# A change to a kernel

A Trainium2 kernel in raw Bass. Each change is traced through the code before it is run; then its result is given, and at the end why.

## The inputs

From the reference program:

~~~python
kernel_name = 'mk_early_fusion_d1_tok_img1024_r4_c20d71'
~~~

The reference program's inputs, by name, type and shape:

~~~text
x: float32 [64, 3, 112, 112]
txt: float32 [64, 32, 256]
L0_tok_W1: float32 [768, 256]
L0_tok_b1: float32 [256]
L0_tok_W2: float32 [256, 256]
L0_tok_b2: float32 [256]
L0_attn_w_attn: float32 [768, 256]
L0_attn_w_proj: float32 [256, 256]
L0_ffn_ln1_w: float32 [256]
L0_ffn_ln1_b: float32 [256]
L0_ffn_ln2_w: float32 [256]
L0_ffn_ln2_b: float32 [256]
L0_ffn_attn_gate_w: float32 [256, 8]
L0_ffn_q_w: float32 [8, 256, 128]
L0_ffn_q_b: float32 [8, 128]
L0_ffn_k_w: float32 [256, 128]
L0_ffn_k_b: float32 [128]
L0_ffn_v_w: float32 [256, 128]
L0_ffn_v_b: float32 [128]
L0_ffn_o_w: float32 [8, 128, 256]
L0_ffn_o_b: float32 [8, 256]
L0_ffn_rel_table: float32 [129, 128]
L0_ffn_ff_gate_w: float32 [256, 16]
L0_ffn_ff_w1: float32 [16, 256, 128]
L0_ffn_ff_b1: float32 [16, 128]
L0_ffn_ff_w2: float32 [16, 128, 256]
L0_ffn_ff_b2: float32 [16, 256]
~~~

## The kernel

This version passes the check below. Parts that the changes do not touch are left out, as marked.

~~~python
from contextlib import ExitStack
from itertools import islice
import concourse.bass as bass
from concourse import mybir
F32 = mybir.dt.float32
BF16 = mybir.dt.bfloat16
ALU = mybir.AluOpType
ACT = mybir.ActivationFunctionType
AX = mybir.AxisListType
NSEQ, NPATCH, NTEXT = 64, 49, 32
T = NPATCH + NTEXT
D = 256
DC = D // 128
PATCH = 3 * 16 * 16
PC = PATCH // 128
NB = 4
G = NSEQ // NB
GT = NB * T
GP = NB * NPATCH
NT = 3
# ... lines 21 to 37 stand in the diff
        self.sem, self.per = handle, per
    def at(self, g, n):
        return g * self.per + n
def build(nc, A, out):
    ctx = ExitStack()
    with ctx:
        def sb(name, shape, dt=F32):
            return ctx.enter_context(nc.sbuf_tensor(name, shape, dt))
        def bank(name):
            return ctx.enter_context(nc.psum_tensor(name, [128, 512], F32))
        def signal(name, per=1):
            return Signal(ctx.enter_context(nc.semaphore(name)), per)
# ... lines 50 to 54 left out
        wqkv = sb("wqkv", [128, DC, 3 * D])
# ... lines 56 to 69 left out
        ff_w1 = sb("ff_w1", [128, DC, EF, FH])
        ff_b1 = sb("ff_b1", [128, EF])
# ... lines 72 to 80 stand in the diff
        pre_t = sb("pre_t", [128, DC, GP])
# ... lines 82 to 89 left out
        normed = sb("normed", [TT, NT, D])
        h_new = sb("h_new", [TT, NT, D])
# ... lines 92 to 106 stand in the diff
        lg2 = sb("lg2", [TT, NT * EF])
        chosen = sb("chosen", [TT, NT * EF])
# ... lines 109 to 112 left out
        gsum = sb("gsum", [TT, NB])
# ... lines 114 to 128 stand in the diff
        ghi = sb("ghi", [TT, NT, EF], BF16)
# ... lines 130 to 136 stand in the diff
        g2Tb = sb("g2Tb", [3 * EF, GT], BF16)
        relu_t = sb("relu_t", [128, 2, GT])
# ... lines 139 to 141 left out
        pa = [bank(f"pa{i}") for i in range(4)]
# ... lines 143 to 149 stand in the diff
        pool_const = signal("pool_const")
# ... lines 151 to 157 stand in the diff
        htok_ps = signal("htok_ps", 2)
# ... lines 159 to 165 stand in the diff
        proj_ps = signal("proj_ps", 2)
        xnT_ps = signal("xnT_ps", 2)
        qe_ps = signal("qe_ps", EA)
        k2_ps = signal("k2_ps")
# ... lines 170 to 176 stand in the diff
        xn2T_ps = signal("xn2T_ps", 2)
# ... lines 178 to 183 left out
        hT_act = signal("hT_act", DC)
# ... lines 185 to 191 stand in the diff
        qe_act = signal("qe_act", EA)
        k2_act = signal("k2_act")
        g1T_act = signal("g1T_act")
        gexp_act = signal("gexp_act", 2)
        sr_act = signal("sr_act", 2 * NB)
        s2_exp = signal("s2_exp", NB)
        p2T_act = signal("p2T_act", 2 * NB)
# ... lines 199 to 203 left out
        a_step = signal("a_step", 0)
        h1_dve = signal("h1_dve", DC)
        hres_dve = signal("hres_dve", 2)
# ... lines 207 to 214 stand in the diff
        lg_dve = signal("lg_dve", 2)
        less_dve = signal("less_dve", 2)
        gates1_dve = signal("gates1_dve")
        sr_dve = signal("sr_dve", 2 * NB)
        s2_max = signal("s2_max", NB)
        p2_dve = signal("p2_dve", NB)
        ctx_dve = signal("ctx_dve", NB)
        moa_dve = signal("moa_dve", 2)
        gparts_dve = signal("gparts_dve")
# ... lines 224 to 230 stand in the diff
        EARLY = [(tok_w1, "tok_w1"), (tok_w2, "tok_w2"), (tok_b1, "tok_b1"), (tok_b2, "tok_b2"), (ident, "ident"),
                 (wqkv, "wqkv"), (head_of, "head_of"), (alibi, "alibi"), (wproj, "wproj")]
# ... lines 233 to 242 stand in the diff
                body(g, True, True)
            body(G - 1, True, False)
        block = ctx.enter_context(nc.Block())
        @block.sync
        def _(sp):
            sp.sem_inc(out_free.sem, 16)
            for t, name in EARLY[:1]:
                sp.dma_start(t[:], A[name]).then_inc(w_early.sem, 16)
# ... lines 251 to 255 left out
            for t, name in LATE:
                sp.dma_start(t[:], A[name]).then_inc(w_late.sem, 16)
            sp.dma_start(moa_vb[:, :], A["moa_vb"].broadcast_to((T, HD))).then_inc(w_late.sem, 16)
            for i in range(3):
                sp.dma_start(ff_b2[i * EF:(i + 1) * EF, :], A["ff_b2"]).then_inc(w_late.sem, 16)
            def body(g, do_b, do_next):
                if do_next:
                    sp.wait_ge(u_ps.sem, u_ps.at(g, DC))
                    sp.dma_start(xT[:, :, :], A["x"][g + 1]).then_inc(x_in.sem, 16)
# ... lines 265 to 284 stand in the diff
            def transpose_tiles(source, banks):
# ... lines 286 to 324 left out
            def values(g):
                for b in (2, 3, 0, 1):
# ... lines 327 to 343 stand in the diff
                                pe.wait_ge(xn2T_act.sem, xn2T_act.at(gb, 2))
                                pe.wait_ge(g2T_act.sem, g2T_act.at(gb, 1))
                            if e:
                                pe.wait_ge(hid_dve.sem, hid_dve.at(gb, e))
                            mm(p_gate[:, 0:GT], sel[:, e, :], g2Tb[:, :], start=True, stop=True)
                            if e:
                                pe.wait_ge(relu_act.sem, relu_act.at(gb, e))
                            for c in range(DC):
# ... lines 352 to 357 stand in the diff
                                mm(p_acc[m][:, 0:GT], ff_w2[:, e, m * 128:(m + 1) * 128], hid[:, e % 2, :],
# ... lines 359 to 363 left out
                def gates_transposed(gb):
                    pe.wait_ge(gparts_dve.sem, gparts_dve.at(gb, 1))
# ... lines 366 to 369 left out
                def b_end():
                    if not do_b:
                        return
                    pe.wait_ge(acc_act.sem, acc_act.at(gb, DC))
                    for t in range(NT):
                        dst = (p_up, p_up, p_gate)[t][0:TT, (t % 2) * D:(t % 2 + 1) * D]
                        for m in range(DC):
                            last = nc.tensor.transpose(dst[:, m * 128:(m + 1) * 128],
                                                       moeT[:, m, t * TT:(t + 1) * TT], ident[:, :])
# ... lines 379 to 428 stand in the diff
                s1_scores(0)
                fill(1)
# ... lines 431 to 438 stand in the diff
                    fill(1)
                pe.wait_ge(y1_dve.sem, y1_dve.at(g, NB))
# ... lines 441 to 475 left out
                for e in range(EA):
# ... lines 477 to 483 left out
                    elif e >= 4:
                        pe.wait_ge(qe_act.sem, qe_act.at(g, e - 3))
                    for c in range(DC):
# ... lines 487 to 538 stand in the diff
                    p2_transposes(b)
                    fill(1)
                    ctx_product(b)
                if do_next:
                    pe.wait_ge(p2T_act.sem, p2T_act.at(g, 2 * NB))
# ... lines 544 to 550 stand in the diff
                        mm(dst, ctxT[:, e, t * TT:(t + 1) * TT], moa_ow[:, e, :], start=(e == 0), stop=False)
# ... lines 552 to 582 left out
                else:
                    gb = g
                    left = iter(UNITS)
# ... lines 586 to 598 left out
        def _(act):
            A_ = nc.scalar.activation
# ... lines 601 to 605 left out
            def embedded(g):
                for m in range(DC):
                    act.wait_ge(emb_ps.sem, emb_ps.at(g, m + 1))
                    A_(hT[:, m, :, 0:NPATCH], pa[m][:, 0:GP].rearrange("p (b t) -> p b t", b=NB), ACT.Identity,
                       bias=tok_b2[:, m:m + 1], scale=0.5).then_inc(hT_act.sem, 1)
            def normed_tokens(g):
                for m in range(DC):
                    act.wait_ge(nT_ps.sem, nT_ps.at(g, m + 1))
                    A_(nT[:, m, :], pa[m][:, 0:GT], ACT.Copy).then_inc(nT_act.sem, 1)
            def queries1(g):
                act.wait_ge(qk_ps.sem, qk_ps.at(g, 1))
                A_(q1, pa[3][:, 0:GT], ACT.Copy).then_inc(qk_act.sem, 1)
# ... lines 618 to 624 stand in the diff
                for c in range(DC):
                    act.wait_ge(qk_ps.sem, qk_ps.at(g, DC + c + 1))
# ... lines 627 to 633 stand in the diff
                left = iter(UNITS if do_b else [])
                gb = g - 1
                def fill(n):
                    nonlocal left, gb
                    for kind, e in islice(left, n):
                        if kind == "up":
                            act.wait_ge(up_ps.sem, up_ps.at(gb, e + 1))
                            A_(relu_t[:, e % 2, :], p_up[:, 0:GT], ACT.Relu, bias=ff_b1[:, e:e + 1]).then_inc(relu_act.sem, 1)
                def b_end():
                    if do_b:
                        for m in range(DC):
                            act.wait_ge(acc_ps.sem, acc_ps.at(gb, m + 1))
                            A_(moeT[:, m, :], p_acc[m][:, 0:GT], ACT.Copy).then_inc(acc_act.sem, 1)
                def store():
                    if do_b:
# ... lines 649 to 663 stand in the diff
                    A_(g2T[:, :], p_acc[1][0:3 * EF, 0:GT], ACT.Copy)
                    A_(g2Tb[:, :], p_acc[1][0:3 * EF, 0:GT], ACT.Copy).then_inc(g2T_act.sem, 1)
                if do_b:
                    gates2_out()
                fill(1)
# ... lines 669 to 676 stand in the diff
                for m in range(DC):
                    act.wait_ge(yT_ps.sem, yT_ps.at(g, m + 1))
                    A_(yT[:, m, :], pa[m][:, 0:GT], ACT.Copy).then_inc(yT_act.sem, 1)
                fill(1)
                fill(FILL_LN)
                for m in range(DC):
# ... lines 683 to 685 left out
                    A_(nT[:, m, :], pa[m][:, 0:GT], ACT.Identity, scale=ln1[:, 0, m:m + 1],
                       bias=ln1[:, 1, m:m + 1]).then_inc(xnT_act.sem, 1)
                fill(1)
                act.wait_ge(k2_ps.sem, k2_ps.at(g, 1))
                A_(krel[:, :, 0:T], pa[1][:, 0:GT].rearrange("p (b t) -> p b t", b=NB), ACT.Identity,
# ... lines 691 to 711 stand in the diff
                       ACT.Copy).then_inc(ctx_act.sem, 1)
                s2_out(0)
# ... lines 714 to 724 stand in the diff
                    fill(1)
# ... lines 726 to 738 left out
                for m in range(DC):
                    act.wait_ge(xn2T_ps.sem, xn2T_ps.at(g, m + 1))
                    A_(xn2T[:, m, :], (p_up, p_gate)[m][:, 0:GT], ACT.Identity, scale=ln2[:, 0, m:m + 1],
                       bias=ln2[:, 1, m:m + 1]).then_inc(xn2T_act.sem, 1)
# ... lines 743 to 751 left out
                else:
                    gb = g
                    left = iter(UNITS)
# ... lines 755 to 770 left out
        def _(pool):
            nc.gpsimd.memset(neg_half[:, :], -0.5).then_inc(pool_const.sem, 1)
            nc.gpsimd.memset(two[:, :, :], BIG).then_inc(pool_const.sem, 1)
            nc.gpsimd.memset(v_aug[:, :, :, HD1:HD1 + 1], 1.0).then_inc(pool_const.sem, 1)
            def power(g, n):
                pool.wait_ge(var_dve.sem, var_dve.at(g, n))
# ... lines 777 to 803 stand in the diff
                    s2_less_max(b)
# ... lines 805 to 815 left out
        def _(dve):
# ... lines 817 to 820 left out
            def step(g, ins):
                steps[0] += 1
                ins.then_inc(a_step.sem, 1)
                dve.wait_ge(a_step.sem, g * BODY_STEPS + steps[0])
# ... lines 825 to 853 left out
            def body(g, do_b, do_next):
                steps[0] = FIRST_STEPS
                left = iter(UNITS if do_b else [])
                gb = g - 1
# ... lines 858 to 900 left out
# ... lines 901 to 920 stand in the diff
                s1_bias(0)
                fill(1)
                s1_bias(1)
# ... lines 924 to 931 left out
                if not do_b:
                    dve.wait_ge(w_late.sem, W_LATE)
                    V.tensor_scalar(moa_qb[:, :], moa_qb[:, :], HD ** -0.5, None, ALU.mult)
                    for b in range(NB):
# ... lines 936 to 942 stand in the diff
                dve.wait_ge(proj_ps.sem, proj_ps.at(g, 2))
                V.tensor_tensor(h_res[:, 2, :], h_new[:, 2, :], pa[3][0:TT, 0:D], ALU.add).then_inc(res_dve.sem, 1)
                dve.wait_ge(res_dve.sem, res_dve.at(g, 2))
                if do_b:
                    dve.wait_ge(out_free.sem, out_free.at(gb, 16))
# ... lines 948 to 953 left out
                V.tensor_copy(lg[0:T, 0:NB * EA], pa[0][0:T, 0:NB * EA]).then_inc(lg_dve.sem, 1)
                dve.wait_ge(v2_ps.sem, v2_ps.at(g, 1))
                V.tensor_tensor(v2[:, :, :], pa[2][0:T, :].rearrange("p (b d) -> p b d", b=NB),
# ... lines 957 to 976 stand in the diff
                                  pa[3][:, 0:4 * T].rearrange("p (e t) -> p e t", e=4)).then_inc(ctx_dve.sem, 1)
                gates_of(T, NB, EA, 1, gates1[:, :, :], gates1_dve, lambda: s2_out(0))
                dve.wait_ge(gates1_dve.sem, gates1_dve.at(g, 1))
# ... lines 980 to 1024 left out
                else:
                    gb = g
                    left = iter(UNITS)
# ... lines 1028 to 1035 left out
def kernel(x, txt, L0_tok_W1, L0_tok_b1, L0_tok_W2, L0_tok_b2, L0_attn_w_attn, L0_attn_w_proj, L0_ffn_ln1_w,
# ... lines 1037 to 1042 left out
    def rows(a, *shape):
# ... lines 1044 to 1068 left out
    q, k = np.arange(T)[:, None], np.arange(T)[None, :]
# ... lines 1070 to 1081 stand in the diff
    A = {name: nc.dram_tensor(name + "_in", a.shape, F32, kind="ExternalInput").ap() for name, a in arrays.items()}
# ... lines 1083 to 1087 left out
~~~

## The check

Each version is built for the chip and then run in the instruction-level simulator with its race detector on. The run must end, and the outputs must be finite and agree with the reference within bounds. A version can fail by a data race, a semaphore race, a deadlock, NaN or inf, wrong values, a read of memory that it has not written, or a refusal by the build. The simulator fills memory that was never written with NaN and refuses most reads of bytes that still belong to an earlier tile.

## Change 1, to the kernel above

~~~diff
--- before.py
+++ after.py
@@ -21,17 +21,21 @@
 TT = GT // NT
 NH, HD1 = 16, 16
 HC = 128 // HD1
-HR = NH // 4
 EA, HD = 8, 128
 MAXP = 64
 NREL = 2 * MAXP + 1
 RW = 2 * T - 1
 KW = T + RW
 EF, FH = 16, 128
+PT = 108
+NP = HC * T // PT
 EPS = 1e-5
 BIG = 1e30
 FIRST_STEPS, BODY_STEPS = 2, 41
+GATES_AT = 2
 FILL_LN, FILL_S2 = 7, 2
+PIECES = [(e, q, (e * T + q) // PT, (e * T + q) % PT, min(T - q, PT - (e * T + q) % PT))
+          for e in range(EA // 2) for q in range(T) if q == 0 or (e * T + q) % PT == 0]
 UNITS = [("up", 0)] + [u for e in range(1, EF) for u in (("up", e), ("down", e - 1))] + [("down", EF - 1)]
 class Signal:
     def __init__(self, handle, per):
@@ -72,9 +76,10 @@
         ff_w2 = sb("ff_w2", [128, EF, D])
         ff_b2 = sb("ff_b2", [3 * EF, D])
         ident = sb("ident", [128, 128])
-        alibi = sb("alibi", [T, NH * T])
+        alibi = sb("alibi", [PT, DC, NP * T])
         head_of = sb("head_of", [128, HC])
         sel = sb("sel", [3 * EF, EF, FH], BF16)
+        expert_of = sb("expert_of", [3 * EF, EF])
         neg_half = sb("neg_half", [TT, NT])
         xT = sb("xT", [128, PC, GP])
         tanh_t = sb("tanh_t", [128, DC, GP])
@@ -92,15 +97,17 @@
         normed1 = sb("normed1", [TT, NT, D])
         nT = sb("nT", [128, DC, GT])
         v_aug = sb("v_aug", [T, NB, NH, HD1 + 1])
-        s1 = sb("s1", [T, 2, NH, T])
-        s1max = sb("s1max", [T, 2, NH])
-        p1T = sb("p1T", [T, NH, T])
+        scores_room = sb("scores_room", [PT, NB * NP * T])
+        s1 = scores_room[:].rearrange("p (s c i t) -> p s c i t", s=2, c=DC, i=NP)
+        s1max = sb("s1max", [PT, 2, DC, NP])
+        p1T = sb("p1T", [T, NH * T])
         y_rec = sb("y_rec", [T, NH])
         yT = sb("yT", [128, DC, GT])
         src = sb("src", [TT, NT, D])
-        qeT = sb("qeT", [128, EA, GT])
-        kT = qeT[:, 0:DC, :]
-        q1 = qeT[:, DC, :]
+        qeT = sb("qeT", [128, NB, EA * T])
+        qe_flat = qeT[:].rearrange("p b e -> p (b e)")
+        kT = qe_flat[:, 0:DC * GT].rearrange("p (c t) -> p c t", c=DC)
+        q1 = qe_flat[:, DC * GT:(DC + 1) * GT]
         krel = sb("krel", [128, NB, KW])
         v2 = sb("v2", [T, NB, HD])
         lg = sb("lg", [TT, NT * EF])
@@ -114,15 +121,17 @@
         grec = sb("grec", [TT, NB])
         gates1 = sb("gates1", [T, NB, EA])
         gates1T = sb("gates1T", [EA, GT])
-        sr_q8 = sb("sr", [128, NB, EA, KW])
-        sr = sr_q8[0:T]
-        q8 = sr_q8[:].rearrange("p b e t -> p (b e t)")[:, 0:DC * HC * GT].rearrange("p (c h t) -> p c h t", c=DC, h=HC)
-        relb = s1[:, :].rearrange("p s (b e) t -> p (s b) e t", e=EA)
-        s2max = sb("s2max", [T, NB, EA])
-        s2sum = sb("s2sum", [T, NB, EA])
-        s2rec = sb("s2rec", [T, NB, EA])
-        s2fac = sb("s2fac", [T, NB, EA])
-        p2T = p1T[:, 0:EA, :]
+        sr_q8 = sb("sr", [128, NB, NP, KW])
+        sr = sr_q8[0:PT]
+        q8 = sr_q8[:].rearrange("p b e t -> p (b e t)")[:, 0:DC * HC * GT].rearrange("p (c b h) -> p c b h", c=DC, b=NB)
+        relb = scores_room[:].rearrange("p (b i t) -> p b i t", b=NB, i=NP)
+        gate_rows = sb("gate_rows", [NB * NP, PT])
+        gate_pairs = sb("gate_pairs", [PT, NB, NP])
+        s2max = sb("s2max", [PT, NB, NP])
+        s2sum = sb("s2sum", [PT, NB, NP])
+        s2rec = sb("s2rec", [PT, NB, NP])
+        s2fac = sb("s2fac", [PT, NB, NP])
+        p2T = p1T[:, 0:EA * T]
         ctxT = sb("ctxT", [128, EA, GT])
         moa_x = sb("moa_x", [TT, NT, D])
         gates2 = sb("gates2", [TT, NT, EF])
@@ -130,7 +139,6 @@
         gmid = sb("gmid", [TT, NT, EF], BF16)
         gparts = sb("gparts", [TT, NT, 3, EF])
         y1 = ctxT[0:T].rearrange("p e t -> p (e t)")[:, 0:NB * D].rearrange("p (b d) -> p b d", b=NB)
-        sel32 = sr_q8[0:3 * EF].rearrange("p b e t -> p (b e t)")[:, DC * HC * GT:DC * HC * GT + EF * FH]
         base = sb("base", [TT, NT, D])
         xn2T = sb("xn2T", [128, DC, GT])
         g2T = sb("g2T", [3 * EF, GT])
@@ -143,7 +151,8 @@
         p_up = bank("p_up")
         p_gate = bank("p_gate")
         p_acc = [bank(f"p_acc{i}") for i in range(2)]
-        rel_dram = nc.dram_tensor("rel_scratch", [NB, T, EA, RW], F32, kind="Internal")
+        rel_dram = nc.dram_tensor("rel_scratch", [NB, EA * T, RW], F32, kind="Internal")
+        gate_dram = nc.dram_tensor("gate_scratch", [NB, EA, T], F32, kind="Internal")
         w_early = signal("w_early")
         w_late = signal("w_late")
         const_done = signal("const_done")
@@ -151,7 +160,9 @@
         x_in = signal("x_in", 16)
         txt_in = signal("txt_in", 16 * DC)
         rel_out = [signal(f"rel_out{b}", 16) for b in range(NB)]
-        relb_in = [signal(f"relb_in{b}", 16) for b in range(NB)]
+        relb_in = [signal(f"relb_in{b}", 16 * len(PIECES)) for b in range(NB)]
+        gates_out = signal("gates_out", 16)
+        gates_in = signal("gates_in", 16)
         out_free = signal("out_free", 16)
         u_ps = signal("u_ps", DC)
         emb_ps = signal("emb_ps", DC)
@@ -159,7 +170,7 @@
         nT_ps = signal("nT_ps", 2)
         qk_ps = signal("qk_ps", 4)
         v_ps = signal("v_ps", NB // 2)
-        s1_ps = signal("s1_ps", 4 * NB)
+        s1_ps = signal("s1_ps", DC * NB)
         p1T_ps = signal("p1T_ps", 3 * NB)
         y1_ps = signal("y1_ps", NB)
         yT_ps = signal("yT_ps", DC)
@@ -170,7 +181,8 @@
         v2_ps = signal("v2_ps")
         lg1_ps = signal("lg1_ps")
         g1T_ps = signal("g1T_ps")
-        sr_ps = signal("sr_ps", 4 * NB)
+        gp_ps = signal("gp_ps")
+        sr_ps = signal("sr_ps", 3 * NB)
         p2T_ps = signal("p2T_ps", 2 * NB)
         ctx_ps = signal("ctx_ps", 2 * NB)
         moa_ps = signal("moa_ps", 2)
@@ -185,7 +197,7 @@
         nT_act = signal("nT_act", 2)
         qk_act = signal("qk_act", 4)
         v_act = signal("v_act", NB // 2)
-        s1_exp = signal("s1_exp", 2 * NB)
+        s1_exp = signal("s1_exp", DC * NB)
         p1T_act = signal("p1T_act", 3 * NB)
         yT_act = signal("yT_act", DC)
         xnT_act = signal("xnT_act", 2)
@@ -207,8 +219,8 @@
         var_dve = signal("var_dve", 4)
         norm1_dve = signal("norm1_dve")
         norm_dve = signal("norm_dve", 2)
-        s1_max = signal("s1_max", 2 * NB)
-        s1_add = signal("s1_add", 4 * NB)
+        s1_max = signal("s1_max", DC * NB)
+        s1_add = signal("s1_add", DC * NB)
         y1_dve = signal("y1_dve", NB)
         res_dve = signal("res_dve", 2)
         v2_dve = signal("v2_dve")
@@ -224,7 +236,7 @@
         hid_dve = signal("hid_dve", EF)
         out_dve = signal("out_dve", 2)
         rstd_pool = signal("rstd_pool", 4)
-        s1_sub = signal("s1_sub", 2 * NB)
+        s1_sub = signal("s1_sub", DC * NB)
         s2_add = signal("s2_add", NB)
         s2_sub = signal("s2_sub", NB)
         q8_pool = signal("q8_pool")
@@ -233,10 +245,8 @@
         LATE = [(ln1, "ln1"), (ln2, "ln2"), (moa_gw, "moa_gw"), (moa_qw, "moa_qw"), (moa_qb, "moa_qb"),
                 (moa_kw, "moa_kw"), (moa_kb, "moa_kb"), (moa_vw, "moa_vw"), (moa_ow, "moa_ow"),
                 (moa_ob, "moa_ob"), (rel, "rel"), (ff_gw, "ff_gw"), (ff_w1, "ff_w1"),
-                (ff_b1, "ff_b1"), (ff_w2, "ff_w2"), (sel32, "sel32")]
+                (ff_b1, "ff_b1"), (ff_w2, "ff_w2"), (expert_of, "expert_of")]
         W_EARLY, W_LATE = 16 * len(EARLY), 16 * (len(LATE) + 4)
-        def s1_order(b):
-            return (1, 2, 0, 3) if b == 0 else (0, 1, 2, 3)
         def loop(engine, body):
             body(0, False, True)
             with engine.Fori(1, G - 1) as g:
@@ -265,20 +275,34 @@
                     sp.wait_ge(htok_ps.sem, htok_ps.at(g, 2))
                     for c in range(DC):
                         sp.dma_start(hT[:, c, :, NPATCH:T], A["txt"][g + 1, :, c]).then_inc(txt_in.sem, 16)
-                for b in range(NB + 1):
-                    if b < NB:
-                        sp.wait_ge(sr_act.sem, sr_act.at(g, 2 * b + 2))
-                        sp.wait_ge(sr_dve.sem, sr_dve.at(g, 2 * b + 2))
-                        sp.dma_start(rel_dram.ap()[b], sr[:, b, :, T:KW]).then_inc(rel_out[b].sem, 16)
-                    if b:
-                        skewed = bass.AP(tensor=rel_dram, offset=(b - 1) * T * EA * RW + T - 1,
-                                         ap=[[EA * RW - 1, T], [RW, EA], [1, T]])
-                        sp.wait_ge(rel_out[b - 1].sem, rel_out[b - 1].at(g, 16))
-                        sp.dma_start(relb[:, b - 1], skewed).then_inc(relb_in[b - 1].sem, 16)
+                def rel_back(b):
+                    sp.wait_ge(rel_out[b].sem, rel_out[b].at(g, 16))
+                    for e, q, tile, row, rows in PIECES:
+                        skewed = bass.AP(tensor=rel_dram, offset=(b * EA * T + e * T + q) * RW + T - 1 - q,
+                                         ap=[[RW - 1, rows], [EA // 2 * T * RW, 2], [1, T]])
+                        sp.dma_start(relb[row:row + rows, b, tile:tile + NP // 2 + 1:NP // 2, :],
+                                     skewed).then_inc(relb_in[b].sem, 16)
+                for b in range(NB):
+                    sp.wait_ge(sr_act.sem, sr_act.at(g, 2 * b + 2))
+                    sp.wait_ge(sr_dve.sem, sr_dve.at(g, 2 * b + 2))
+                    sp.dma_start(rel_dram.ap()[b].rearrange("(i p) r -> p i r", p=PT),
+                                 sr[:, b, :, T:KW]).then_inc(rel_out[b].sem, 16)
+                    if b == 0:
+                        sp.wait_ge(g1T_act.sem, g1T_act.at(g, 1))
+                        sp.dma_start(gate_dram.ap().rearrange("b e t -> e b t"),
+                                     gates1T[:, :].rearrange("e (b t) -> e b t", b=NB)).then_inc(gates_out.sem, 16)
+                    else:
+                        rel_back(b - 1)
+                    if b == 1:
+                        sp.wait_ge(gates_out.sem, gates_out.at(g, 16))
+                        sp.dma_start(gate_rows[:, :], bass.AP(tensor=gate_dram, offset=0,
+                                                              ap=[[PT, NB * NP], [1, PT]])).then_inc(gates_in.sem, 16)
+                rel_back(NB - 1)
             loop(sp, body)
             sp.wait_ge(out_free.sem, 16 * (G + 1))
             for b in range(NB):
                 sp.wait_ge(rel_out[b].sem, 16 * G)
+            sp.wait_ge(gates_out.sem, 16 * G)
         @block.tensor
         def _(pe):
             mm = nc.tensor.matmul
@@ -327,17 +351,18 @@
                     if b == 2:
                         pe.wait_ge(qk_act.sem, qk_act.at(g, 1))
                     elif b == 0:
-                        pe.wait_ge(qk_act.sem, qk_act.at(g, 3))
-                    for c in range(DC):
-                        last = mm(pa[0 if b < 2 else 3][0:T, (b % 2) * D:(b % 2 + 1) * D], nT[:, c, b * T:(b + 1) * T], wqkv[:, c, 2 * D:3 * D],
+                        pe.wait_ge(qk_act.sem, qk_act.at(g, 2))
+                    for c in range(DC):
+                        last = mm(pa[2 if b < 2 else 3][0:T, (b % 2) * D:(b % 2 + 1) * D], nT[:, c, b * T:(b + 1) * T], wqkv[:, c, 2 * D:3 * D],
                                   start=(c == 0), stop=(c == DC - 1))
                     if b % 2:
                         last.then_inc(v_ps.sem, 1)
             def body(g, do_b, do_next):
                 left = iter(UNITS if do_b else [])
                 gb = g - 1
+                ups = 0
                 def fill(n):
-                    nonlocal left, gb
+                    nonlocal left, gb, ups
                     for kind, e in islice(left, n):
                         if kind == "up":
                             if e == 0:
@@ -352,6 +377,7 @@
                                 last = mm(p_up[:, 0:GT], ff_w1[:, c, e, :], xn2T[:, c, :],
                                           start=(c == 0), stop=(c == DC - 1))
                             last.then_inc(up_ps.sem, 1)
+                            ups = e + 1
                         else:
                             pe.wait_ge(hid_dve.sem, hid_dve.at(gb, e + 1))
                             for m in range(DC):
@@ -379,50 +405,37 @@
                         if t:
                             last.then_inc(out_ps.sem, 1)
                 def s1_scores(b):
-                    for n, r in enumerate(s1_order(b)):
-                        if b == 0:
-                            if n == 0:
-                                pe.wait_ge(qk_act.sem, qk_act.at(g, 4))
-                            elif n == 1:
-                                pe.wait_ge(q8_pool.sem, q8_pool.at(g, 1))
-                            elif n == 2:
-                                pe.wait_ge(v_act.sem, v_act.at(g, 2))
-                        elif b == 1:
-                            pe.wait_ge(s1_add.sem, s1_add.at(g, s1_order(0).index(r) + 1))
+                    for c in range(DC):
+                        if b == 0 and c == 0:
+                            pe.wait_ge(qk_act.sem, qk_act.at(g, 4))
+                        elif b == 0:
+                            pe.wait_ge(q8_pool.sem, q8_pool.at(g, 1))
+                        elif b == 1 and c == 0:
+                            pe.wait_ge(v_act.sem, v_act.at(g, 2))
+                        elif c == 1 and b >= 2:
+                            pe.wait_ge(y1_dve.sem, y1_dve.at(g, b - 1))
+                        for i in range(NP):
+                            last = mm(pa[2 * (b % 2) + c][0:PT, i * T:(i + 1) * T], q8[:, c, b, i * PT:(i + 1) * PT],
+                                      kT[:, c, b * T:(b + 1) * T], start=True, stop=True)
+                        last.then_inc(s1_ps.sem, 1)
+                def p1_transposes(b, parts):
+                    for k in parts:
+                        if k < 2:
+                            pe.wait_ge(s1_exp.sem, s1_exp.at(g, 2 * b + k + 1))
                         else:
-                            if n == 0:
-                                pe.wait_ge(s1_add.sem, s1_add.at(g, 4 * b))
-                                pe.wait_ge(p1T_act.sem, p1T_act.at(g, 3 * (b - 1)))
-                            elif n == 3:
-                                pe.wait_ge(y1_dve.sem, y1_dve.at(g, b - 1))
-                        for i in range(HR):
-                            h = HR * r + i
-                            last = mm(pa[r][0:T, i * T:(i + 1) * T], q8[:, h // HC, h % HC, b * T:(b + 1) * T],
-                                      kT[:, h // HC, b * T:(b + 1) * T], start=True, stop=True)
-                        last.then_inc(s1_ps.sem, 1)
-                def p1_transposes(b):
-                    for j in range(NH):
-                        if j % 6 == 0:
-                            pe.wait_ge(s1_exp.sem, s1_exp.at(g, 2 * b + (1 if j == 0 else 2)))
-                            if b + 1 < NB:
-                                pe.wait_ge(s1_add.sem, s1_add.at(g, 4 * (b + 1) + j // 6 + 1))
-                            else:
-                                pe.wait_ge(p1T_act.sem, p1T_act.at(g, 3 * (b - 1) + j // 6 + 1))
-                        last = nc.tensor.transpose(pa[j // 6][0:T, (j % 6) * T:(j % 6 + 1) * T],
-                                                   s1[:, b % 2, j, :], ident[0:T, 0:T])
-                        if j in (5, 11, NH - 1):
-                            last.then_inc(p1T_ps.sem, 1)
+                            pe.wait_ge(p1T_act.sem, p1T_act.at(g, 3 * b + 1))
+                        for i in range(4 * k, 4 * k + 4):
+                            last = nc.tensor.transpose(pa[2 * (b % 2) + k % 2][0:T, i % 4 * PT:(i % 4 + 1) * PT],
+                                                       s1[:, b % 2, i // NP, i % NP, :], ident[0:PT, 0:PT])
+                        last.then_inc(p1T_ps.sem, 1)
                 def y1_product(b):
                     for h in range(NH):
-                        if h % 6 == 0:
-                            pe.wait_ge(p1T_act.sem, p1T_act.at(g, 3 * b + h // 6 + 1))
-                            if h == 0:
-                                if b + 1 < NB:
-                                    pe.wait_ge(s1_add.sem, s1_add.at(g, 4 * (b + 2)))
-                                else:
-                                    pe.wait_ge(y1_dve.sem, y1_dve.at(g, b))
-                        last = mm(pa[3][0:T, h * (HD1 + 1):(h + 1) * (HD1 + 1)], p1T[:, h, :], v_aug[:, b, h, :],
-                                  start=True, stop=True)
+                        if h in (0, 5, 10):
+                            pe.wait_ge(p1T_act.sem, p1T_act.at(g, 3 * b + h // 5 + 1))
+                        if h == 0:
+                            pe.wait_ge(p1T_act.sem, p1T_act.at(g, 3 * b + 2))
+                        last = mm(pa[2 * (b % 2) + 1][0:T, h * (HD1 + 1):(h + 1) * (HD1 + 1)],
+                                  p1T[:, h * T:(h + 1) * T], v_aug[:, b, h, :], start=True, stop=True)
                     last.then_inc(y1_ps.sem, 1)
                 if do_b:
                     gates_transposed(gb)
@@ -431,8 +444,9 @@
                 s1_scores(1)
                 fill(2)
                 for b in range(NB):
-                    p1_transposes(b)
+                    p1_transposes(b, (0, 1))
                     fill(1)
+                    p1_transposes(b, (2,))
                     y1_product(b)
                     if b + 2 < NB:
                         s1_scores(b + 2)
@@ -487,52 +501,59 @@
                         last = mm(pa[i][:, 0:GT], moa_qw[:, c, e, :], nT[:, c, :], start=(c == 0), stop=(c == DC - 1))
                     last.then_inc(qe_ps.sem, 1)
                 def s2_scores(b):
-                    for e in range(EA):
-                        i = e // 2
-                        if e % 2 == 0:
-                            if b == 0:
-                                if i < 3:
-                                    pe.wait_ge(qe_act.sem, qe_act.at(g, EA - 2 + i))
-                            elif i < 2:
-                                pe.wait_ge(sr_act.sem, sr_act.at(g, 2 * (b - 1) + i + 1))
+                    for j in range(3):
+                        n = 3 * b + j
+                        if n < 3:
+                            pe.wait_ge(qe_act.sem, qe_act.at(g, EA - 2 + n))
+                            if n == 0:
+                                pe.wait_ge(qe_act.sem, qe_act.at(g, EA))
+                        elif n >= 4:
+                            before, part = (n - 4) // 3, (n - 4) % 3
+                            if part == 1:
+                                pe.wait_ge(sr_dve.sem, sr_dve.at(g, 2 * before + 2))
                             else:
-                                pe.wait_ge(sr_dve.sem, sr_dve.at(g, 2 * (b - 1) + i - 1))
-                        last = mm(pa[i][0:T, (e % 2) * KW:(e % 2 + 1) * KW], qeT[:, e, b * T:(b + 1) * T],
-                                  krel[:, b, :], start=True, stop=True)
-                        if e % 2:
-                            last.then_inc(sr_ps.sem, 1)
+                                pe.wait_ge(sr_act.sem, sr_act.at(g, 2 * before + part // 2 + 1))
+                        for i in range(2):
+                            last = mm(pa[n % 4][0:PT, i * KW:(i + 1) * KW],
+                                      qeT[:, b, (2 * j + i) * PT:(2 * j + i + 1) * PT], krel[:, b, :],
+                                      start=True, stop=True)
+                        last.then_inc(sr_ps.sem, 1)
                 def p2_transposes(b):
                     pe.wait_ge(p2_dve.sem, p2_dve.at(g, b + 1))
                     for i in range(2):
                         if b == 0 and do_next:
                             pe.wait_ge(u_act.sem, u_act.at(g + 1, i + 1))
-                        for j in range(4):
-                            last = nc.tensor.transpose(pa[i][0:T, j * T:(j + 1) * T], sr[:, b, 4 * i + j, 0:T],
-                                                       ident[0:T, 0:T])
+                        for j in range(NP // 2):
+                            last = nc.tensor.transpose(pa[i][0:T, j * PT:(j + 1) * PT], sr[:, b, NP // 2 * i + j, 0:T],
+                                                       ident[0:PT, 0:PT])
                         last.then_inc(p2T_ps.sem, 1)
                 def ctx_product(b):
                     for i in range(2):
                         pe.wait_ge(p2T_act.sem, p2T_act.at(g, 2 * b + i + 1))
-                        if b == 0:
-                            pe.wait_ge(sr_dve.sem, sr_dve.at(g, 2 * NB))
-                            pe.wait_ge(g1T_act.sem, g1T_act.at(g, 1))
-                        elif i == 0:
+                        if b and i == 0:
                             pe.wait_ge(ctx_act.sem, ctx_act.at(g, b))
-                        else:
+                        elif b:
                             pe.wait_ge(ctx_dve.sem, ctx_dve.at(g, b))
-                        mm(pa[2 + i][:, 0:4 * T], v2[:, b, :],
-                           p2T[:, 4 * i:4 * i + 4, :].rearrange("p e t -> p (e t)"),
+                        mm(pa[2 + i][:, 0:4 * T], v2[:, b, :], p2T[:, 4 * i * T:4 * (i + 1) * T],
                            start=True, stop=True).then_inc(ctx_ps.sem, 1)
                 for b in range(NB):
+                    if b == GATES_AT:
+                        pe.wait_ge(gates1_dve.sem, gates1_dve.at(g, 1))
+                        if do_b:
+                            pe.wait_ge(hid_dve.sem, hid_dve.at(gb, ups))
+                        for i in range(NB):
+                            last = mm(p_gate[0:EA, i * T:(i + 1) * T], gates1[:, i, :], ident[0:T, 0:T],
+                                      start=True, stop=True)
+                        last.then_inc(g1T_ps.sem, 1)
                     s2_scores(b)
                 pe.wait_ge(sr_act.sem, sr_act.at(g, 2 * NB))
+                pe.wait_ge(sr_dve.sem, sr_dve.at(g, 2 * NB))
+                pe.wait_ge(g1T_act.sem, g1T_act.at(g, 1))
                 if do_next:
                     patches(g + 1)
-                pe.wait_ge(gates1_dve.sem, gates1_dve.at(g, 1))
-                pe.wait_ge(sr_dve.sem, sr_dve.at(g, 2 * NB - 1))
-                for b in range(NB):
-                    last = mm(pa[2][0:EA, b * T:(b + 1) * T], gates1[:, b, :], ident[0:T, 0:T], start=True, stop=True)
-                last.then_inc(g1T_ps.sem, 1)
+                pe.wait_ge(gates_in.sem, gates_in.at(g, 16))
+                mm(pa[2][0:PT, 0:NB * NP], gate_rows[:, :], ident[0:NB * NP, 0:NB * NP],
+                   start=True, stop=True).then_inc(gp_ps.sem, 1)
                 fill(FILL_S2)
                 for b in range(NB):
                     fill(1)
@@ -544,7 +565,6 @@
                     embeddings(g + 1)
                 pe.wait_ge(ctx_act.sem, ctx_act.at(g, NB))
                 pe.wait_ge(ctx_dve.sem, ctx_dve.at(g, NB))
-                pe.wait_ge(g1T_act.sem, g1T_act.at(g, 1))
                 def moa_output(t):
                     dst = pa[2 + t // 2][0:TT, (t % 2) * D:(t % 2 + 1) * D]
                     for e in range(EA):
@@ -618,7 +638,7 @@
             def queries0(g, heads):
                 act.wait_ge(qk_ps.sem, qk_ps.at(g, 2))
                 for h in heads:
-                    last = A_(q8[:, 0, h, :], pa[2][:, 0:GT], ACT.Copy, scale=head_of[:, h:h + 1])
+                    last = A_(q8[:, 0, :, h * T:(h + 1) * T], pa[2][:, 0:GT].rearrange("p (b t) -> p b t", b=NB), ACT.Copy, scale=head_of[:, h:h + 1])
                 if heads[-1] == HC - 1:
                     last.then_inc(qk_act.sem, 1)
             def keys(g):
@@ -627,7 +647,7 @@
                     A_(kT[:, c, :], pa[c][:, 0:GT], ACT.Copy).then_inc(qk_act.sem, 1)
             def values(g, n):
                 act.wait_ge(v_ps.sem, v_ps.at(g, n))
-                b, i = ((2, 3), (0, 0))[n - 1]
+                b, i = ((2, 3), (0, 2))[n - 1]
                 A_(v_aug[:, b:b + 2, :, 0:HD1], pa[i][0:T, :].rearrange("p (b h d) -> p b h d", b=2, h=NH),
                    ACT.Copy).then_inc(v_act.sem, 1)
             def body(g, do_b, do_next):
@@ -649,15 +669,13 @@
                         act.wait_ge(out_dve.sem, out_dve.at(gb, 2))
                         act.dma_start(out[gb], out_t[:, :, :]).then_inc(out_free.sem, 16)
                 def s1_soft(b):
-                    for i in range(2):
-                        half = slice(i * HC, (i + 1) * HC)
-                        act.wait_ge(s1_sub.sem, s1_sub.at(g, 2 * b + i + 1))
-                        A_(s1[:, b % 2, half], s1[:, b % 2, half], ACT.Exp).then_inc(s1_exp.sem, 1)
-                def p1_out(b):
-                    for i in range(3):
-                        act.wait_ge(p1T_ps.sem, p1T_ps.at(g, 3 * b + i + 1))
-                        n = (6, 6, NH - 12)[i]
-                        A_(p1T[:, 6 * i:6 * i + n, :], pa[i][0:T, 0:n * T].rearrange("p (h t) -> p h t", h=n),
+                    for c in range(DC):
+                        act.wait_ge(s1_sub.sem, s1_sub.at(g, 2 * b + c + 1))
+                        A_(s1[:, b % 2, c], s1[:, b % 2, c], ACT.Exp).then_inc(s1_exp.sem, 1)
+                def p1_out(b, parts):
+                    for k in parts:
+                        act.wait_ge(p1T_ps.sem, p1T_ps.at(g, 3 * b + k + 1))
+                        A_(p1T[:, 4 * k * PT:4 * (k + 1) * PT], pa[2 * (b % 2) + k % 2][0:T, 0:4 * PT],
                            ACT.Copy).then_inc(p1T_act.sem, 1)
                 def gates2_out():
                     act.wait_ge(g2T_ps.sem, g2T_ps.at(gb, 1))
@@ -669,8 +687,9 @@
                 s1_soft(0)
                 fill(2)
                 for b in range(NB):
-                    p1_out(b)
+                    p1_out(b, (0, 1))
                     fill(1)
+                    p1_out(b, (2,))
                     if b + 1 < NB:
                         s1_soft(b + 1)
                     fill(1)
@@ -691,21 +710,20 @@
                    bias=moa_kb[:, 0:1]).then_inc(k2_act.sem, 1)
                 for e in range(EA):
                     act.wait_ge(qe_ps.sem, qe_ps.at(g, e + 1))
-                    A_(qeT[:, e, :], pa[(e + 3) % 4][:, 0:GT], ACT.Identity, scale=HD ** -0.5,
+                    A_(qeT[:, :, e * T:(e + 1) * T], pa[(e + 3) % 4][:, 0:GT].rearrange("p (b t) -> p b t", b=NB), ACT.Identity, scale=HD ** -0.5,
                        bias=moa_qb[:, e:e + 1]).then_inc(qe_act.sem, 1)
                 def s2_out(b):
-                    for i in range(2):
-                        act.wait_ge(sr_ps.sem, sr_ps.at(g, 4 * b + i + 1))
-                        A_(sr[:, b, 2 * i:2 * i + 2, :],
-                           pa[i][0:T, 0:2 * KW].rearrange("p (e k) -> p e k", e=2), ACT.Copy).then_inc(sr_act.sem, 1)
+                    for j in (0, 2):
+                        act.wait_ge(sr_ps.sem, sr_ps.at(g, 3 * b + j + 1))
+                        A_(sr[:, b, 2 * j:2 * j + 2, :], pa[(3 * b + j) % 4][0:PT, 0:2 * KW].rearrange("p (i k) -> p i k", i=2),
+                           ACT.Copy).then_inc(sr_act.sem, 1)
                 def s2_soft(b):
                     act.wait_ge(s2_sub.sem, s2_sub.at(g, b + 1))
                     A_(sr[:, b, :, 0:T], sr[:, b, :, 0:T], ACT.Exp).then_inc(s2_exp.sem, 1)
                 def p2_out(b):
                     for i in range(2):
                         act.wait_ge(p2T_ps.sem, p2T_ps.at(g, 2 * b + i + 1))
-                        A_(p2T[:, 4 * i:4 * i + 4, :], pa[i][0:T, 0:4 * T].rearrange("p (e t) -> p e t", e=4),
-                           ACT.Copy).then_inc(p2T_act.sem, 1)
+                        A_(p2T[:, 4 * i * T:4 * (i + 1) * T], pa[i][0:T, 0:4 * T], ACT.Copy).then_inc(p2T_act.sem, 1)
                 def ctx_out(b):
                     act.wait_ge(ctx_ps.sem, ctx_ps.at(g, 2 * b + 1))
                     A_(ctxT[:, 0:4, b * T:(b + 1) * T], pa[2][:, 0:4 * T].rearrange("p (e t) -> p e t", e=4),
@@ -714,11 +732,12 @@
                 act.wait_ge(less_dve.sem, less_dve.at(g, 1))
                 A_(gexp[0:T, 0:NB * (EA + 1)], less[0:T, 0:NB * (EA + 1)], ACT.Exp).then_inc(gexp_act.sem, 1)
                 for b in range(1, NB):
+                    if b == GATES_AT:
+                        act.wait_ge(g1T_ps.sem, g1T_ps.at(g, 1))
+                        A_(gates1T[:, :], p_gate[0:EA, 0:GT], ACT.Copy).then_inc(g1T_act.sem, 1)
                     s2_out(b)
                 if do_next:
                     hidden(g + 1)
-                act.wait_ge(g1T_ps.sem, g1T_ps.at(g, 1))
-                A_(gates1T[:, :], pa[2][0:EA, 0:GT], ACT.Copy).then_inc(g1T_act.sem, 1)
                 s2_soft(0)
                 fill(FILL_S2)
                 for b in range(NB):
@@ -777,27 +796,28 @@
                 nc.gpsimd.tensor_tensor(rstd[:, :], vareps[:, :], neg_half[:, :], ALU.pow).then_inc(rstd_pool.sem, 1)
             def queries1(g):
                 pool.wait_ge(qk_act.sem, qk_act.at(g, 1))
-                nc.gpsimd.tensor_tensor(q8[:, 1], q1.unsqueeze(1).broadcast_to((128, HC, GT)),
-                                        head_of[:, :].unsqueeze(2).broadcast_to((128, HC, GT)),
-                                        ALU.mult).then_inc(q8_pool.sem, 1)
+                for b in range(NB):
+                    last = nc.gpsimd.tensor_tensor(q8[:, 1, b].rearrange("p (h t) -> p h t", h=HC),
+                                                   q1[:, b * T:(b + 1) * T].unsqueeze(1).broadcast_to((128, HC, T)),
+                                                   head_of[:, :].unsqueeze(2).broadcast_to((128, HC, T)), ALU.mult)
+                last.then_inc(q8_pool.sem, 1)
             def body(g, do_b, do_next):
                 for b in range(NB):
-                    for i in range(2):
-                        half = slice(i * HC, (i + 1) * HC)
-                        pool.wait_ge(s1_max.sem, s1_max.at(g, 2 * b + i + 1))
-                        nc.gpsimd.tensor_tensor(s1[:, b % 2, half], s1[:, b % 2, half],
-                                                s1max[:, b % 2, half].unsqueeze(2).broadcast_to((T, HC, T)),
+                    for c in range(DC):
+                        pool.wait_ge(s1_max.sem, s1_max.at(g, 2 * b + c + 1))
+                        nc.gpsimd.tensor_tensor(s1[:, b % 2, c], s1[:, b % 2, c],
+                                                s1max[:, b % 2, c].unsqueeze(2).broadcast_to((PT, NP, T)),
                                                 ALU.subtract).then_inc(s1_sub.sem, 1)
                 power(g, 2)
                 power(g, 3)
                 def s2_sum(b):
-                    pool.wait_ge(relb_in[b].sem, relb_in[b].at(g, 16))
+                    pool.wait_ge(relb_in[b].sem, relb_in[b].at(g, 16 * len(PIECES)))
                     nc.gpsimd.tensor_tensor(sr[:, b, :, 0:T], sr[:, b, :, 0:T], relb[:, b],
                                             ALU.add).then_inc(s2_add.sem, 1)
                 def s2_less_max(b):
                     pool.wait_ge(s2_max.sem, s2_max.at(g, b + 1))
                     nc.gpsimd.tensor_tensor(sr[:, b, :, 0:T], sr[:, b, :, 0:T],
-                                            s2max[:, b].unsqueeze(2).broadcast_to((T, EA, T)),
+                                            s2max[:, b].unsqueeze(2).broadcast_to((PT, NP, T)),
                                             ALU.subtract).then_inc(s2_sub.sem, 1)
                 for b in range(NB):
                     s2_sum(b)
@@ -901,20 +921,15 @@
                 def s1_bias(b):
                     if b >= 2 or do_b:
                         dve.wait_ge(p1T_ps.sem, p1T_ps.at(g, 3 * (b - 1)))
-                    for n, r in enumerate(s1_order(b)):
-                        dve.wait_ge(s1_ps.sem, s1_ps.at(g, 4 * b + n + 1))
-                        V.tensor_tensor(s1[:, b % 2, HR * r:HR * r + HR, :],
-                                        pa[r][0:T, 0:HR * T].rearrange("p (h t) -> p h t", h=HR),
-                                        alibi[:, HR * r * T:HR * (r + 1) * T].rearrange("p (h t) -> p h t", h=HR),
-                                        ALU.add).then_inc(s1_add.sem, 1)
-                        if n >= 2:
-                            half = slice((n - 2) * 2 * HR, (n - 1) * 2 * HR)
-                            dve.wait_ge(s1_add.sem, s1_add.at(g, 4 * b + n + 1))
-                            V.tensor_reduce(s1max[:, b % 2, half], s1[:, b % 2, half], AX.X,
-                                            ALU.max).then_inc(s1_max.sem, 1)
+                    for c in range(DC):
+                        dve.wait_ge(s1_ps.sem, s1_ps.at(g, 2 * b + c + 1))
+                        V.tensor_tensor(s1[:, b % 2, c], pa[2 * (b % 2) + c][0:PT, 0:NP * T].rearrange("p (i t) -> p i t", i=NP),
+                                        alibi[:, c].rearrange("p (i t) -> p i t", i=NP), ALU.add).then_inc(s1_add.sem, 1)
+                        dve.wait_ge(s1_add.sem, s1_add.at(g, 2 * b + c + 1))
+                        V.tensor_reduce(s1max[:, b % 2, c], s1[:, b % 2, c], AX.X, ALU.max).then_inc(s1_max.sem, 1)
                 def y1_out(b):
                     dve.wait_ge(y1_ps.sem, y1_ps.at(g, b + 1))
-                    y = pa[3][0:T, 0:NH * (HD1 + 1)].rearrange("p (h d) -> p h d", h=NH)
+                    y = pa[2 * (b % 2) + 1][0:T, 0:NH * (HD1 + 1)].rearrange("p (h d) -> p h d", h=NH)
                     step(g, V.reciprocal(y_rec[:, :], y[:, :, HD1]))
                     V.tensor_tensor(y1[:, b, :].rearrange("p (h d) -> p h d", h=NH), y[:, :, 0:HD1],
                                     y_rec[:, :].unsqueeze(2).broadcast_to((T, NH, HD1)), ALU.mult).then_inc(y1_dve.sem, 1)
@@ -936,7 +951,8 @@
                         V.tensor_copy(krel[:, b, T + T - 1 - MAXP:T + T + MAXP], rel[:, :])
                         V.tensor_copy(krel[:, b, T:T + T - 1 - MAXP], rel[:, 0:1].broadcast_to((128, T - 1 - MAXP)))
                         V.tensor_copy(krel[:, b, T + T + MAXP:KW], rel[:, NREL - 1:NREL].broadcast_to((128, T - 1 - MAXP)))
-                    V.tensor_copy(sel[:, :, :].rearrange("p e f -> p (e f)"), sel32[:, :]).then_inc(const_done.sem, 1)
+                    V.tensor_copy(sel[:, :, :],
+                                  expert_of[:, :].unsqueeze(2).broadcast_to((3 * EF, EF, FH))).then_inc(const_done.sem, 1)
                 dve.wait_ge(proj_ps.sem, proj_ps.at(g, 1))
                 V.tensor_tensor(h_res[:, 0:2, :], h_new[:, 0:2, :], pa[2][0:TT, :].rearrange("p (t d) -> p t d", t=2),
                                 ALU.add).then_inc(res_dve.sem, 1)
@@ -957,20 +973,22 @@
                                 moa_vb[:, :].unsqueeze(1).broadcast_to((T, NB, HD)), ALU.add).then_inc(v2_dve.sem, 1)
                 dve.wait_ge(lg_dve.sem, lg_dve.at(g, 1))
                 def s2_out(b):
-                    for i in range(2):
-                        dve.wait_ge(sr_ps.sem, sr_ps.at(g, 4 * b + i + 3))
-                        V.tensor_copy(sr[:, b, 4 + 2 * i:6 + 2 * i, :],
-                                      pa[2 + i][0:T, 0:2 * KW].rearrange("p (e k) -> p e k", e=2)).then_inc(sr_dve.sem, 1)
+                    dve.wait_ge(sr_ps.sem, sr_ps.at(g, 3 * b + 2))
+                    V.tensor_copy(sr[:, b, 2:4, :], pa[(3 * b + 1) % 4][0:PT, 0:2 * KW].rearrange("p (i k) -> p i k", i=2)
+                                  ).then_inc(sr_dve.sem, 2)
                 def s2_top(b):
                     dve.wait_ge(s2_add.sem, s2_add.at(g, b + 1))
                     V.tensor_reduce(s2max[:, b, :], sr[:, b, :, 0:T], AX.X, ALU.max).then_inc(s2_max.sem, 1)
                 def s2_factor(b):
+                    if b == 0:
+                        dve.wait_ge(gp_ps.sem, gp_ps.at(g, 1))
+                        V.tensor_copy(gate_pairs[:, :, :], pa[2][0:PT, 0:NB * NP].rearrange("p (b i) -> p b i", b=NB))
                     dve.wait_ge(s2_exp.sem, s2_exp.at(g, b + 1))
                     step(g, V.tensor_reduce(s2sum[:, b, :], sr[:, b, :, 0:T], AX.X, ALU.add))
                     step(g, V.reciprocal(s2rec[:, b, :], s2sum[:, b, :]))
-                    step(g, V.tensor_tensor(s2fac[:, b, :], s2rec[:, b, :], gates1[:, b, :], ALU.mult))
+                    step(g, V.tensor_tensor(s2fac[:, b, :], s2rec[:, b, :], gate_pairs[:, b, :], ALU.mult))
                     V.tensor_tensor(sr[:, b, :, 0:T], sr[:, b, :, 0:T],
-                                    s2fac[:, b].unsqueeze(2).broadcast_to((T, EA, T)), ALU.mult).then_inc(p2_dve.sem, 1)
+                                    s2fac[:, b].unsqueeze(2).broadcast_to((PT, NP, T)), ALU.mult).then_inc(p2_dve.sem, 1)
                 def ctx_out(b):
                     dve.wait_ge(ctx_ps.sem, ctx_ps.at(g, 2 * b + 2))
                     V.tensor_copy(ctxT[:, 4:8, b * T:(b + 1) * T],
@@ -1070,12 +1088,11 @@
     slopes = (2.0 ** -0.5 * (2.0 ** -0.5) ** np.arange(NH)).astype(np.float32)
     bias = np.where((k <= q)[:, None, :], slopes[None, :, None] * (k - q).astype(np.float32)[:, None, :],
                     np.float32(-BIG))
-    selectors = np.tile(np.repeat(np.eye(EF, dtype=np.float32), FH, axis=1), (3, 1))
     arrays |= {
         "ident": np.eye(128, dtype=np.float32),
-        "alibi": bias.reshape(T, NH * T).astype(np.float32),
+        "alibi": bias.astype(np.float32).swapaxes(0, 1).reshape(DC, NP, PT, T).transpose(2, 0, 1, 3).reshape(PT, DC, NP * T),
         "head_of": np.repeat(np.eye(HC, dtype=np.float32), HD1, axis=0) * np.float32(HD1 ** -0.5),
-        "sel32": selectors,
+        "expert_of": np.tile(np.eye(EF, dtype=np.float32), (3, 1)),
     }
     arrays = {name: np.ascontiguousarray(a) for name, a in arrays.items()}
     nc = bacc.Bacc("TRN2", target_bir_lowering=False, num_devices=1)
~~~

### Trace

1. Hunks in order.
   - Constants: HR goes; PT=108, NP=8*81/108=6, GATES_AT and PIECES arrive.
   - Buffers: alibi becomes [108,2,486]; expert_of replaces sel32; scores_room [108,1944] holds s1 and relb; p1T becomes flat; qeT becomes [128,4,648] with kT and q1 as flat views; sr becomes [108,4,6,242]; q8 becomes (c b h); gate_rows and gate_pairs are new.
   - Scratch and semaphores: rel_scratch is reshaped, gate_scratch added; relb_in per 96; gates_out, gates_in and gp_ps new; s1 signals per 8; sr_ps per 12.
   - SP: six skewed loads per b, and a gate round trip.
   - PE: value bank pa2, s1 banks 2*(b%2)+c, three transpose parts, rotating s2 banks, gates in p_gate.
   - ACT, Pool, DVE: matching evacuations; sr_dve rises by 2; gate_pairs copy.
   - Host: alibi and expert_of arrays.

2. Do the views fit? s1 is 2*2*6*81=1944 and relb is 4*6*81=1944. q8 needs 2*8*324=5184 of 4*6*242=5808. kT takes flat columns 0..647 and q1 648..971 of 2592. alibi, the score room and sr all shrink by more than the additions, so space closes. PSUM rows: 486, 432, 484, 324 columns, each within 512.

3. Is the packed row order consistent? Row c*648+i*108+p equals h*81+q. `bias...swapaxes(0, 1).reshape(DC, NP, PT, T)` has 104976 elements, which is 2*6*108*81, in that order. Transposed chunks land at 108*i, so `p1T[:, h * T:(h + 1) * T]` is keys by queries of head h. The values agree.

4. Value banks: b=2,3 go to pa3 and b=0,1 to pa2. `qk_act.at(g, 2)` must cover the reads of pa2 by queries0. The call order on ACT is left out. The qk_ps waits are 1, 2, 3, 4 for q1, q0, k0, k1, which is consistent with count 2 being q0; nothing printed contradicts it. ACT values read `(0, 2)`, matching PE.

5. s1 banks. b=0 c=0 writes pa0 after qk_act 4; c=1 writes pa1 after q8_pool. b=1 writes pa2 and pa3 after v_act 2. b=2 c=0 rewrites pa0, last read by p1_out part 2 of b=0; y1_product(0) at h=10 waited p1T_act 3. b=2 c=1 rewrites pa1 after y1_dve 1. b=3 does the same with y1_dve 2. No bank is open.

6. Transposes: k=0 takes chunks 0..3 (c=0) after s1_exp 2b+1; k=1 takes 4..7 after 2b+2; k=2 reuses the first bank after p1T_act 3b+1. Do heads read unfinished parts? Part 0 covers columns 0..431, heads 0..4 end at 405. Head 5 waits for part 1, heads up to 9 end at 810 below 864, head 10 waits for part 2. The y1 bank held part 1, and `3 * b + 2` is waited at h==0. p1T is rewritten for b+1 only after PE transposes issued behind y1_product(b); matmuls complete in order by the Trainium skill's TensorE page.

7. s1 overwrites. s1_bias(2) waits p1T_ps 3, all parts of b=0. s1_bias(0) of the next group waits at(g,-3), which covers b=2 of the previous group. It also overlays relb, whose Pool reads were followed by s2_add and the DVE s2_top waits. The relb loads follow sr_act 4, hence every score transpose.

8. s2 rotation. n=0 waits for all of qe_act 8, so the four banks are clear, n=3 included. n=4 waits sr_act 1 (n=0), n=5 sr_dve 2 (n=1), n=6 sr_act 2 (n=2), n=7 sr_act 3 (n=3), n=11 sr_dve 6 (n=7). ACT copies j=0,2 from (3b+j)%4 and DVE j=1. `then_inc(sr_dve.sem, 2)` gives 8 per group, equal to per. Is a step of 2 legal? The Trainium skill's overview lists compute increments as 1; the waits are all even counts, and no printed line refuses it. It stays a small build risk.

9. PIECES by hand: (0,0,0,0,81), (1,0,0,81,27), (1,27,1,0,54), (2,0,1,54,54), (2,54,2,0,27), (3,0,2,27,81), 324 rows. Slice tile:tile+4:3 gives tile and tile+3, up to 2,5. The source step 324*161 equals three tiles. Skew starts at 80-q and each row steps 160. All 108 rows of six tiles are filled. Six DMAs share a semaphore, but Pool waits only for 96, the full total, as the DMA page demands.

10. Gate trip. gates1T is written to gate_dram in (b,e,t), then read as [24,108] rows b*6+i after gates_out 16. The matmul with ident yields [108,24], read as (b i). Next group's rewrite of either buffer follows PE's gates_in wait. pa2 is free by sr_dve 8. ctx_product(0) overwrites pa2 after p2T_act, which follows p2_dve, a later DVE instruction than the gate_pairs copy.

11. Does s2fac read gate_pairs too early, since the copy has no increment? Two `step` waits complete later DVE instructions on a strict FIFO engine before s2fac issues. That closes.

12. p_gate for gates: PE first waits `hid_dve.at(gb, ups)`, clearing DVE's read of the last up unit. No fill lies between this matmul and the g1T_act wait. For g=0 nothing used p_gate. Can it deadlock? Printed ACT fills before s2 are 1+2+8+1+7+1=20, all ahead of its s2 work. DVE's fill positions are partly left out. ACT waits g1T_ps after s2_out(1), and PE's b=1 scores need only b=0 evacuations. SP's g1T_act wait needs nothing SP has yet to issue. No cycle appears.

13. p2 transposes use 3*108=324 columns, read as four 81-wide experts; bank reuse is covered by ctx_product's p2T_act wait. moa_output's dropped g1T_act wait is replaced by the earlier one. Pool's four q8 pieces increment on the last; each core runs its share in order. sel from expert_of gives the same selector, written after W_LATE, whose list length is unchanged. DVE step calls stay the same in number, so 41 holds.

14. No fault is found. The riskiest access is the p_gate borrow, closed by the hid_dve and g1T_act waits. The remaining doubt is the unseen ACT query order, the DVE fills and the increment of 2. The forecast is a pass.

Verdict before the run: it passes the check (chance of passing: 83 in 100).

### Result

The version failed with a data race.

~~~text
RaceCondition: Single-core race (core 0)
WRITE(y_rec) without proper synchronization with prior op READ(y_rec) which is DVE instruction #38, but this WRITE is only synchronized with DVE instructions through #37.
Prior Instruction I-3188 : DVE TensorTensor wait:S[a_step]>=5 out=[dt.float32@ctxT_set+512:[[2592, 81], [1, 256]]] in=[dt.float32@pa1_set:[[512, 81], [17, 16], [1, 16]], dt.float32@y_rec_set:[[16, 81], [1, 16], [0, 16]]] op=AluOpType.mult  update:S[y1_dve]++1
Current Instruction I-3190 : DVE Reciprocal wait:S[y1_ps]>=4 out=[dt.float32@y_rec_set:[[16, 81], [1, 16]]] in=[dt.float32@pa3_set+16:[[512, 81], [17, 16]]]  update:S[a_step]++1
~~~

## Trying a fix

The message sets a read of `y_rec` by the multiply I-3188 (reading pa1, writing offset 512, so `y1_out(2)`) against its rewrite by the reciprocal I-3190 (reading pa3, so `y1_out(3)`). That reciprocal waits only `y1_ps` 4, which orders it after DVE #37; the multiply is #38. Before the change `y1_product(3)` waited `y1_dve` 3, because every product used pa3. The change alternates banks and drops that wait. `s1_scores(2)` and `s1_scores(3)` still wait `y1_dve` 1 and 2, ahead of products 1 and 2; nothing covers 3. With a single `y_rec` buffer, a repair must finish multiply b-1 before reciprocal b. Waiting on `y1_dve` in `y1_out` does so at the reuse and leaves PE's alternating banks alone. The printed `gate_pairs` and `s1max` reuses are covered by step waits and by `p1T_ps`.

~~~diff
--- before.py
+++ after.py
@@ -929,4 +929,6 @@
                         V.tensor_reduce(s1max[:, b % 2, c], s1[:, b % 2, c], AX.X, ALU.max).then_inc(s1_max.sem, 1)
                 def y1_out(b):
+                    if b:
+                        dve.wait_ge(y1_dve.sem, y1_dve.at(g, b))
                     dve.wait_ge(y1_ps.sem, y1_ps.at(g, b + 1))
                     y = pa[2 * (b % 2) + 1][0:T, 0:NH * (HD1 + 1)].rearrange("p (h d) -> p h d", h=NH)
~~~

At `b=3` the wait for `y1_dve.at(g, 3)` can pass only after the multiply of `b=2`, so the reciprocal is ordered behind the read. The awaited increments come from earlier DVE instructions, so no cycle arises, and no count or buffer changes. The run stopped in the first group, so the gate round trip, the `sr_dve` step of 2 and the left-out DVE fills are still untested; that is the main risk. Chance of passing: 80 in 100.

The patched version passed the check.

The run confirms that the new wait closes the race and that the gate round trip, the `sr_dve` step of 2 and the rest of change 1 pass the check; the patched version was not run on a chip. It cures the fault. At b=1 and b=2 the wait repeats order already present. At b=3 it adds the order that the message found missing. The order through DVE #37 comes from the `a_step` wait on I-3188, which covers the reciprocal of `y1_out(2)`, and not from `y1_ps` 4, as the try has it. `y1_product(3)` could instead carry the wait on PE.

## Why change 1 failed

The rule comes from the message: in the check, a DVE write over bytes that an earlier DVE instruction reads needs, with no explicit drain between them, a path of awaited semaphores from that read, or from a later DVE instruction. Before the change, the PE bank wait also supplied that path for the SBUF scratch.

Harm on a chip is unclear. The Trainium skill's VectorE page says that an instruction which is not held may start before the pipe empties; the measurements cited there are of read-after-write.

The trace in hindsight. No step visited `y_rec`. Step 6 examined `y1_product` and cited its new `3 * b + 2` wait, but never listed what left with the removed `pe.wait_ge(y1_dve.sem, y1_dve.at(g, b))`. Step 5 counted `y1_dve` 1 and 2 and ended "No bank is open". That looks at PSUM banks, as if the waits guarded only those.

Listing what `y1_out` touches would have shown a single `y_rec` buffer reused on each b, and so a need to trace `y1_ps` back to `y1_dve` for every b.

Of the `step` calls, step 13 checked only that their number was unchanged. `step` waits on the reciprocal, not on the multiply that follows it.

Step 8's doubt about `then_inc(sr_dve.sem, 2)` is not the fault. The patched version keeps that line, and the check accepts it. Step 14 is false where it says "No fault is found" and forecasts a pass; its list of remaining doubts leaves out the reuse of `y_rec`.

To carry over. When a change drops a wait, trace every reuse that the wait ordered, and not only the one it was written for. Here a second PSUM bank made the wait needless for the bank, but it also ordered the reuse of a single SBUF scratch buffer. Check the last trip in particular, where the next trip's waits no longer stand in for it.
